# Recommendation tower: embedding lookups, pairwise dot products and a three-layer MLP

A Trainium2 kernel in raw Bass, and a series of changes to it. Each change is traced through the code, then its result is given.

The kernel handles 512 samples as four batch tiles of 128 and builds `embT`, the transposed embeddings of 27 features. Eleven features come from one-hot matmuls: the sync queue loads tables and broadcast ids, the vector and scalar engines build the one-hot chunks, and the tensor engine multiplies them. The other sixteen are indirect gathers on the pool queue into `emb`, which has three slots, and the tensor engine transposes them four at a time; each such result lands in a PSUM bank of `fill` and is copied out to `embT`. Per tile, matmuls then form the pairwise products in `gram`, the scalar and vector engines merge them into `prod`, and turns and three layers give `y_sb`. Every order between queues is an explicit semaphore wait, with `filled` counting the 27 fills in a fixed order.

## The inputs

The reference program's inputs, by name, type and shape:

~~~text
dense_ctx: float32 [512, 16]
ids: int32 [512, 27]
tbl_0: float32 [1250, 128]
tbl_1: float32 [12500, 128]
tbl_2: float32 [1250, 128]
tbl_3: float32 [1250, 128]
tbl_4: float32 [1000, 128]
tbl_5: float32 [1000, 128]
tbl_6: float32 [1000, 128]
tbl_7: float32 [12500, 128]
tbl_8: float32 [12500, 128]
tbl_9: float32 [125000, 128]
tbl_10: float32 [1000, 128]
tbl_11: float32 [1250, 128]
tbl_12: float32 [12500, 128]
tbl_13: float32 [12500, 128]
tbl_14: float32 [1000, 128]
tbl_15: float32 [1250, 128]
tbl_16: float32 [12500, 128]
tbl_17: float32 [1250, 128]
tbl_18: float32 [1000, 128]
tbl_19: float32 [1250, 128]
tbl_20: float32 [12500, 128]
tbl_21: float32 [12500, 128]
tbl_22: float32 [1000, 128]
tbl_23: float32 [1000, 128]
tbl_24: float32 [1000, 128]
tbl_25: float32 [1250, 128]
tbl_26: float32 [1250, 128]
W_top1: float32 [367, 512]
b_top1: float32 [512]
W_top2: float32 [512, 256]
b_top2: float32 [256]
W_top3: float32 [256, 1]
~~~

## The kernel

This version passes the check below.

~~~python
import numpy as np
import concourse.bass as bass
from concourse import mybir
from contextlib import ExitStack
B = 512
F = 27
D = 128
ND = 16
H1, H2 = 512, 256
P = 128
T = B // P
SLOT = 32
GS = P // SLOT
GROUPS = P // GS
UNIT = 8
GB = 3
HS = 2
HM = HS * SLOT
HN = HS * F
UNITS = GROUPS // UNIT
BANK = 512
HALF = (F - 1) // 2
MERGED = HALF + 1
TURNED = HALF * SLOT
ROWS = HALF * F + HALF
KC = 3
KL = ROWS - (KC - 1) * P
assert 0 < KL and KL + ND <= P
CR = 125
CA = CR // 16 * 16
ROWS_OH = {4: 1000, 5: 1000, 6: 1000, 0: 1250, 10: 1000, 14: 1000, 18: 1000, 2: 1250, 22: 1000, 23: 1000, 24: 1000}
ONEHOT = list(ROWS_OH)
X = len(ONEHOT)
CHS = [r // CR for r in ROWS_OH.values()]
CHM = max(CHS)
KINDS = sorted(set(CHS))
ACT_CS = [1 if ch == KINDS[0] else 2 for ch in CHS]
DVE_CS = [ch - a for ch, a in zip(CHS, ACT_CS)]
NT = 4
GATHERED = [f for f in range(F) if f not in ONEHOT]
NG = len(GATHERED)
assert NG % 2 == 0
ORDER = ONEHOT + GATHERED
TRANS = 4
TG = [(a, min(a + TRANS, NG)) for a in range(0, NG, TRANS)]
NTG = len(TG)
EB = 3
MC = H1 // P
MC2 = H2 // P
WARM = 11
TURN_BUSY = 2
BETWEEN = [0, 1, 1, 0, 1, 1, 1, 1, 1, 1, 1]
EARLY_TR = sum(BETWEEN)
assert len(BETWEEN) == X
def fill_order():
    groups = [("tr", t, g) for t in range(T) for g in range(NTG)]
    order = []
    for n in range(X):
        order.append(("oh", n))
        order += groups[:BETWEEN[n]]
        groups = groups[BETWEEN[n]:]
    return order + groups
def tower(nc, ids, ids_t, dense_t, tbls, w1, w2, cols, pick, y):
    fp32, i32 = mybir.dt.float32, mybir.dt.int32
    ALU = mybir.AluOpType
    ACT = mybir.ActivationFunctionType
    FILLS = fill_order()
    FILL_NO = {w: i for i, w in enumerate(FILLS)}
    EARLY = FILLS[:X + EARLY_TR]
    def bank(i):
        return i % 4 if i < len(EARLY) else i % 2
    def before(i):
        return next((j for j in range(i - 1, -1, -1) if bank(j) == bank(i)), None)
    def taker(i):
        return "act" if i < len(EARLY) or i % 2 else "dve"
    def taken_of(i):
        return sum(taker(j) == taker(i) for j in range(i + 1))
    with ExitStack() as ctx:
        def sb(name, shape, dt=fp32):
            return ctx.enter_context(nc.sbuf_tensor(name, shape, dt))
        def pb(name, shape):
            return ctx.enter_context(nc.psum_tensor(name, shape, fp32))
        def sem(name):
            return ctx.enter_context(nc.semaphore(name))
        ids_sb = sb("ids_sb", [P, T, F], i32)
        ids_bc = sb("ids_bc", [P, NT, B], i32)
        table = sb("table", [CR, NT, CHM * D])
        onehot = sb("onehot", [CR, 2, CHM, B])
        row_int = sb("row_int", [P, len(KINDS), CHM], i32)
        row_nos = sb("row_nos", [P, len(KINDS), CHM])
        emb = sb("emb", [P, EB, NG, D])
        embT = sb("embT", [P, T, P, SLOT])
        ident = sb("ident", [P, P])
        prod = sb("prod", [P, 2, GROUPS, MERGED])
        pairs = sb("pairs", [P, 2, TURNED])
        pairsT = sb("pairsT", [P, T, KC, P])
        pick_sb = sb("pick_sb", [P, 3, MERGED], i32)
        w1_sb = sb("w1_sb", [P, KC, H1])
        w2_sb = sb("w2_sb", [P, MC, H2])
        cols_sb = sb("cols_sb", [P, MC + 2 * MC2])
        b1_sb = cols_sb[:, 0:MC]
        b2_sb = cols_sb[:, MC:MC + MC2]
        w3_sb = cols_sb[:, MC + MC2:MC + 2 * MC2]
        h1 = sb("h1", [P, MC, P])
        h2 = sb("h2", [P, MC2, P])
        y_sb = sb("y_sb", [1, B])
        fill = pb("fill", [P, 4, BANK])
        gram = [pb(f"gram{i}", [P, BANK]) for i in range(GB)]
        gram = [g[:, 0:UNIT * HN].rearrange("p (g j) -> p g j", j=HN) for g in gram]
        layer = [fill[:, 2 + i, :] for i in range(2)]
        sums3 = pb("sums3", [1, P])[:]
        ids_in = sem("ids_in")
        idsbc_in = [sem(f"idsbc_in{n}") for n in range(X)]
        table_in = [sem(f"table_in{n}") for n in range(X)]
        w_in = sem("w_in")
        gathered = [[sem(f"gathered{t}_{k}") for k in range(NG // 2)] for t in range(T)]
        row_made = sem("row_made")
        row_ready = sem("row_ready")
        ident_zero = sem("ident_zero")
        ident_ready = sem("ident_ready")
        zeros_ready = sem("zeros_ready")
        onehot_v = sem("onehot_v")
        distance_ready = sem("distance_ready")
        onehot_a = sem("onehot_a")
        filled = sem("filled")
        taken_v = sem("taken_v")
        taken_a = sem("taken_a")
        gram_ready = sem("gram_ready")
        prod_a = sem("prod_a")
        merged = sem("merged")
        columns_ready = sem("columns_ready")
        pairs_ready = sem("pairs_ready")
        turned = sem("turned")
        pairsT_a = sem("pairsT_a")
        pairsT_v = sem("pairsT_v")
        layer1_ready = sem("layer1_ready")
        h1_a = sem("h1_a")
        h1_v = sem("h1_v")
        layer2_ready = sem("layer2_ready")
        h2_a = sem("h2_a")
        h2_v = sem("h2_v")
        layer3_ready = sem("layer3_ready")
        y_ready = sem("y_ready")
        y_out = sem("y_out")
        block = ctx.enter_context(nc.Block())
        @block.sync
        def _(sp):
            def load_onehot(n):
                f = ONEHOT[n]
                if n >= NT:
                    sp.wait_ge(filled, FILL_NO[("oh", n - NT)] + 1)
                sp.dma_start(ids_bc[:, n % NT, :], ids_t[f:f + 1, :].broadcast_to([P, B])).then_inc(idsbc_in[n], 16)
                rows = tbls[f].rearrange("(p c) d -> p (c d)", c=CHS[n])
                size = CHS[n] * D
                sp.dma_start(table[0:CA, n % NT, 0:size], rows[0:CA]).then_inc(table_in[n], 16)
                sp.dma_start(table[CA:CR, n % NT, 0:size], rows[CA:CR]).then_inc(table_in[n], 16)
            sp.dma_start(ids_sb[:], ids.rearrange("(t p) f -> p t f", p=P)).then_inc(ids_in, 16)
            for n in range(NT):
                load_onehot(n)
            sp.dma_start(w1_sb[:], w1).then_inc(w_in, 16)
            sp.dma_start(w2_sb[:], w2.rearrange("(c p) n -> p c n", p=P)).then_inc(w_in, 16)
            sp.dma_start(cols_sb[:], cols).then_inc(w_in, 16)
            sp.dma_start(pick_sb[:], pick).then_inc(w_in, 16)
            sp.dma_start(pairsT[KL:KL + ND, :, KC - 1, :], dense_t.rearrange("n (t b) -> n t b", t=T)).then_inc(w_in, 16)
            for n in range(NT, X):
                load_onehot(n)
            sp.wait_ge(y_ready, T)
            sp.dma_start(y, y_sb[:, :]).then_inc(y_out, 16)
            sp.wait_ge(y_out, 16)
        @block.gpsimd
        def _(pool):
            for k, ch in enumerate(KINDS):
                nc.gpsimd.iota(row_int[:, k, :], pattern=[[1, CHM]], base=0, channel_multiplier=ch).then_inc(row_made, 1)
            nc.gpsimd.memset(ident[:], 0.0).then_inc(ident_zero, 1)
            pool.wait_ge(ident_zero, 1)
            nc.gpsimd.affine_select(out=ident[:], in_=ident[:], compare_op=ALU.not_equal, fill=1.0, base=0,
                                    pattern=[[-1, P]], channel_multiplier=1).then_inc(ident_ready, 1)
            pool.wait_ge(ids_in, 16)
            for t in range(T):
                for g, (a, e) in enumerate(TG):
                    if t >= EB:
                        pool.wait_ge(filled, FILL_NO[("tr", t - EB, g)] + 1)
                    for n in range(a, e):
                        if n % 2 == 0 and t * NG + n >= 4:
                            before = (t * NG + n) // 2 - 2
                            pool.wait_ge(gathered[before // (NG // 2)][before % (NG // 2)], 32)
                        f = GATHERED[n]
                        nc.gpsimd.indirect_dma_start(
                            out=emb[:, t % EB, n, :], out_offset=None, in_=tbls[f],
                            in_offset=bass.IndirectOffsetOnAxis(ap=ids_sb[:, t, f:f + 1], axis=0),
                        ).then_inc(gathered[t][n // 2], 16)
        def row_no(n, c):
            k = KINDS.index(CHS[n])
            return row_nos[0:CR, k, c:c + 1]
        def take_fill(eng, copy, taken, what):
            i = FILL_NO[what]
            eng.wait_ge(filled, i + 1)
            if what[0] == "oh":
                copy(embT[:, :, :, what[1]].rearrange("p t b -> p (t b)"), fill[:, bank(i), :]).then_inc(taken, 1)
            else:
                _, t, g = what
                a, e = TG[g]
                copy(embT[:, t, :, X + a:X + e],
                     fill[:, bank(i), 0:(e - a) * P].rearrange("p (n b) -> p b n", b=P)).then_inc(taken, 1)
        @block.vector
        def _(dve):
            def make_onehot(n):
                if n >= 2:
                    dve.wait_ge(filled, FILL_NO[("oh", n - 2)] + 1)
                dve.wait_ge(idsbc_in[n], 16)
                for c in range(DVE_CS[n]):
                    nc.vector.tensor_scalar(onehot[:, n % 2, c, :], ids_bc[0:CR, n % NT, :], row_no(n, c),
                                            None, ALU.is_equal).then_inc(onehot_v, 1)
            def take_transposes(*groups):
                for t, g in groups:
                    if taker(FILL_NO[("tr", t, g)]) == "dve":
                        take_fill(dve, nc.vector.tensor_copy, taken_v, ("tr", t, g))
            def take_products(t, u):
                i = t * UNITS + u
                dve.wait_ge(prod_a, i + 1)
                for k, col in enumerate((HALF, F, F + HALF)):
                    if k > 0:
                        dve.wait_ge(merged, 3 * i + k)
                    nc.vector.copy_predicated(prod[:, t % 2, u * UNIT:(u + 1) * UNIT, :],
                                              pick_sb[:, k, :].unsqueeze(1).broadcast_to([P, UNIT, MERGED]),
                                              gram[i % GB][:, :, col:col + MERGED]).then_inc(merged, 1)
            def turn(t):
                dve.wait_ge(merged, 3 * UNITS * (t + 1))
                if t >= 2:
                    dve.wait_ge(turned, t - 1)
                by_column = prod[:, t % 2, :, :].rearrange("p g c -> p c g")
                nc.vector.transpose(pairs[:, t % 2, :].rearrange("p (i c) -> p c i", c=HALF),
                                    by_column[:, 0:HALF, :]).then_inc(columns_ready, 1)
                dve.wait_ge(columns_ready, t + 1)
                nc.vector.transpose(pairs[:, t % 2, HALF * F:HALF * F + SLOT],
                                    by_column[:, HALF, :]).then_inc(pairs_ready, 1)
            def take_turned(t):
                dve.wait_ge(turned, t + 1)
                nc.vector.tensor_copy(pairsT[0:KL, t, KC - 1, :], layer[1][0:KL, 0:P]).then_inc(pairsT_v, 1)
            def take_layer1(t):
                dve.wait_ge(layer1_ready, 2 * t + 2)
                if t > 0:
                    dve.wait_ge(layer2_ready, 2 * t)
                for m in (2, 3):
                    nc.vector.tensor_scalar(h1[:, m, :], layer[1][:, (m - 2) * P:(m - 1) * P], b1_sb[:, m:m + 1],
                                            0.0, ALU.add, ALU.max).then_inc(h1_v, 1)
            def take_layer2(t):
                dve.wait_ge(layer2_ready, 2 * t + 2)
                if t > 0:
                    dve.wait_ge(layer3_ready, t)
                nc.vector.tensor_scalar(h2[:, 1, :], layer[1][:, 0:P], b2_sb[:, 1:2], 0.0, ALU.add,
                                        ALU.max).then_inc(h2_v, 1)
            def take_layer3(t):
                dve.wait_ge(layer3_ready, t + 1)
                nc.vector.tensor_copy(y_sb[:, t * P:(t + 1) * P].rearrange("o (g s) -> o s g", s=GS),
                                      sums3.rearrange("o (s g) -> o s g", s=GS)).then_inc(y_ready, 1)
            nc.vector.memset(embT[:, :, :, F:SLOT].rearrange("p t b s -> p (t b) s"), 0.0).then_inc(zeros_ready, 1)
            dve.wait_ge(row_made, len(KINDS))
            nc.vector.tensor_copy(row_nos[:], row_int[:]).then_inc(row_ready, 1)
            dve.wait_ge(row_ready, 1)
            for n in range(X):
                make_onehot(n)
            dve.wait_ge(w_in, 80)
            dve.wait_ge(zeros_ready, 1)
            for u in range(UNITS):
                take_products(0, u)
            turn(0)
            for u in range(UNITS):
                take_products(1, u)
            take_turned(0)
            turn(1)
            take_layer1(0)
            take_transposes((2, 1))
            take_layer2(0)
            take_transposes((2, 2))
            take_turned(1)
            take_layer3(0)
            take_layer1(1)
            take_transposes((2, 3))
            take_layer2(1)
            take_layer3(1)
            for u in range(UNITS):
                take_products(2, u)
            turn(2)
            take_transposes((3, 0))
            take_turned(2)
            take_transposes((3, 1))
            take_layer1(2)
            take_transposes((3, 2))
            take_layer2(2)
            take_layer3(2)
            take_transposes((3, 3))
            for u in range(UNITS):
                take_products(3, u)
            turn(3)
            take_turned(3)
            take_layer1(3)
            take_layer2(3)
            take_layer3(3)
        @block.scalar
        def _(act):
            def take_transposes(*groups):
                for t, g in groups:
                    if taker(FILL_NO[("tr", t, g)]) == "act":
                        take_fill(act, nc.scalar.copy, taken_a, ("tr", t, g))
            def take_products(t, u):
                i = t * UNITS + u
                act.wait_ge(gram_ready, i + 1)
                if t >= 2 and u == 0:
                    act.wait_ge(pairs_ready, t - 1)
                nc.scalar.copy(prod[:, t % 2, u * UNIT:(u + 1) * UNIT, :],
                               gram[i % GB][:, :, 0:MERGED]).then_inc(prod_a, 1)
            def take_turned(t):
                act.wait_ge(turned, t + 1)
                nc.scalar.copy(pairsT[:, t, 0:2, :],
                               layer[0][:, 0:2 * P].rearrange("p (k b) -> p k b", k=2)).then_inc(pairsT_a, 1)
            def take_layer1(t):
                act.wait_ge(layer1_ready, 2 * t + 1)
                if t > 0:
                    act.wait_ge(layer2_ready, 2 * t)
                for m in (0, 1):
                    nc.scalar.activation(h1[:, m, :], layer[0][:, m * P:(m + 1) * P], ACT.Relu,
                                         bias=b1_sb[:, m:m + 1]).then_inc(h1_a, 1)
            def take_layer2(t):
                act.wait_ge(layer2_ready, 2 * t + 1)
                if t > 0:
                    act.wait_ge(layer3_ready, t)
                nc.scalar.activation(h2[:, 0, :], layer[0][:, 0:P], ACT.Relu, bias=b2_sb[:, 0:1]).then_inc(h2_a, 1)
            def onehot_chunk(n):
                if n >= 2:
                    act.wait_ge(filled, FILL_NO[("oh", n - 2)] + 1)
                act.wait_ge(idsbc_in[n], 16)
                for c in range(DVE_CS[n], CHS[n]):
                    nc.scalar.activation(onehot[:, n % 2, c, :], ids_bc[0:CR, n % NT, :], ACT.Abs, bias=row_no(n, c),
                                         scale=-1.0).then_inc(distance_ready, 1)
                for c in range(DVE_CS[n], CHS[n]):
                    act.wait_ge(distance_ready, sum(ACT_CS[:n]) + c - DVE_CS[n] + 1)
                    chunk = onehot[:, n % 2, c, :]
                    nc.scalar.activation(chunk, chunk, ACT.Relu, bias=1.0, scale=-1.0).then_inc(onehot_a, 1)
            act.wait_ge(row_ready, 1)
            onehot_chunk(0)
            onehot_chunk(1)
            act.wait_ge(zeros_ready, 1)
            for what in EARLY:
                take_fill(act, nc.scalar.copy, taken_a, what)
                if what[0] == "oh" and what[1] + 2 < X:
                    onehot_chunk(what[1] + 2)
            act.wait_ge(w_in, 80)
            act.wait_ge(zeros_ready, 1)
            for u in range(UNITS):
                take_products(0, u)
            for u in range(UNITS):
                take_products(1, u)
            take_turned(0)
            take_layer1(0)
            take_transposes((2, 1))
            take_layer2(0)
            take_transposes((2, 2))
            take_turned(1)
            take_layer1(1)
            take_transposes((2, 3))
            take_layer2(1)
            for u in range(UNITS):
                take_products(2, u)
            take_transposes((3, 0))
            take_turned(2)
            take_transposes((3, 1))
            take_layer1(2)
            take_transposes((3, 2))
            take_layer2(2)
            take_transposes((3, 3))
            for u in range(UNITS):
                take_products(3, u)
            take_turned(3)
            take_layer1(3)
            take_layer2(3)
        @block.tensor
        def _(pe):
            def bank_free(i):
                j = before(i)
                if j is not None:
                    pe.wait_ge(taken_v if taker(j) == "dve" else taken_a, taken_of(j))
            def one_hot(n):
                i = FILL_NO[("oh", n)]
                bank_free(i)
                ch = CHS[n]
                pe.wait_ge(table_in[n], 32)
                for c in range(ch):
                    if c >= DVE_CS[n]:
                        pe.wait_ge(onehot_a, sum(ACT_CS[:n]) + c - DVE_CS[n] + 1)
                    else:
                        pe.wait_ge(onehot_v, sum(DVE_CS[:n]) + c + 1)
                    last = nc.tensor.matmul(fill[:, bank(i), :], table[:, n % NT, c * D:(c + 1) * D],
                                            onehot[:, n % 2, c, :], start=(c == 0), stop=(c == ch - 1))
                last.then_inc(filled, 1)
            def transposes(t, g):
                i = FILL_NO[("tr", t, g)]
                bank_free(i)
                a, e = TG[g]
                for k in range(a // 2, e // 2):
                    pe.wait_ge(gathered[t][k], 32)
                for n in range(a, e):
                    last = nc.tensor.transpose(fill[:, bank(i), (n - a) * P:(n - a + 1) * P], emb[:, t % EB, n, :],
                                               ident[:])
                last.then_inc(filled, 1)
            def products(t, u):
                i = t * UNITS + u
                if u == 0:
                    last_fill = max(FILL_NO[("tr", t, NTG - 1)], FILL_NO[("oh", X - 1)])
                    for j in (last_fill - 1, last_fill):
                        pe.wait_ge(taken_v if taker(j) == "dve" else taken_a, taken_of(j))
                if i >= GB:
                    pe.wait_ge(merged, 3 * (i - GB + 1))
                for g in range(UNIT):
                    for h in range(GS // HS):
                        b = (u * UNIT + g) * GS + HS * h
                        pair = embT[:, t, b:b + HS, :]
                        last = nc.tensor.matmul(gram[i % GB][HM * h:HM * (h + 1), g, :],
                                                pair.rearrange("p b s -> p (b s)"), pair[:, :, 0:F],
                                                start=True, stop=True)
                last.then_inc(gram_ready, 1)
            def turn(t):
                pe.wait_ge(pairs_ready, t + 1)
                if t == 0:
                    pe.wait_ge(taken_a, len(EARLY))
                else:
                    pe.wait_ge(h2_a, t)
                    pe.wait_ge(h2_v, t)
                for k in range(KC):
                    rows = KL if k == KC - 1 else P
                    last = nc.tensor.transpose(layer[k // 2][0:rows, k % 2 * P:(k % 2 + 1) * P],
                                               pairs[:, t % 2, k * P:k * P + rows], ident[:])
                last.then_inc(turned, 1)
            def layer1(t, ms):
                pe.wait_ge(pairsT_a, t + 1)
                pe.wait_ge(pairsT_v, t + 1)
                for m in ms:
                    for k in range(KC):
                        rows = KL + ND if k == KC - 1 else P
                        last = nc.tensor.matmul(layer[m // 2][:, m % 2 * P:(m % 2 + 1) * P],
                                                w1_sb[0:rows, k, m * P:(m + 1) * P], pairsT[0:rows, t, k, :],
                                                start=(k == 0), stop=(k == KC - 1))
                last.then_inc(layer1_ready, 1)
            def layer2(t):
                for m2 in range(MC2):
                    if m2 == 1:
                        pe.wait_ge(h1_v, 2 * t + 2)
                    for m in range(MC):
                        pe.wait_ge(h1_a if m < 2 else h1_v, 2 * t + (2 if m2 == 0 and m < 2 else m % 2 + 1))
                        last = nc.tensor.matmul(layer[m2][:, 0:P], w2_sb[:, m, m2 * P:(m2 + 1) * P], h1[:, m, :],
                                                start=(m == 0), stop=(m == MC - 1))
                    last.then_inc(layer2_ready, 1)
            def layer3(t):
                pe.wait_ge(h2_v, t + 1)
                pe.wait_ge(h2_a, t + 1)
                if t > 0:
                    pe.wait_ge(y_ready, t)
                for m2 in range(MC2):
                    last = nc.tensor.matmul(sums3, w3_sb[:, m2:m2 + 1], h2[:, m2, :],
                                            start=(m2 == 0), stop=(m2 == MC2 - 1))
                last.then_inc(layer3_ready, 1)
            def keep_busy(b, count):
                for _ in range(count):
                    nc.tensor.matmul(fill[:, b, :].rearrange("p (r c) -> p r c", r=4), ident[:],
                                     ident[:].unsqueeze(1).broadcast_to([P, 4, P]), start=True, stop=True)
            pe.wait_ge(ident_ready, 1)
            keep_busy(3, WARM)
            for what in EARLY:
                if what[0] == "oh":
                    one_hot(what[1])
                else:
                    transposes(what[1], what[2])
            pe.wait_ge(zeros_ready, 1)
            for u in range(UNITS):
                products(0, u)
            for u in range(UNITS):
                products(1, u)
            pe.wait_ge(w_in, 80)
            turn(0)
            layer1(0, (0, 1))
            layer1(0, (2, 3))
            transposes(2, 1)
            layer2(0)
            transposes(2, 2)
            turn(1)
            layer3(0)
            layer1(1, (0, 1))
            layer1(1, (2, 3))
            transposes(2, 3)
            layer2(1)
            layer3(1)
            for u in range(UNITS):
                products(2, u)
            transposes(3, 0)
            turn(2)
            transposes(3, 1)
            layer1(2, (0, 1))
            layer1(2, (2, 3))
            transposes(3, 2)
            layer2(2)
            layer3(2)
            transposes(3, 3)
            for u in range(UNITS):
                products(3, u)
            keep_busy(0, TURN_BUSY)
            turn(3)
            layer1(3, (0, 1))
            layer1(3, (2, 3))
            layer2(3)
            layer3(3)
def kernel(**inputs):
    import concourse.bacc as bacc
    from concourse.bass_utils import run_bass_kernel_spmd as run
    nc = bacc.Bacc("TRN2", target_bir_lowering=False, num_devices=1)
    arrays = {}
    def give(name, a):
        a = np.ascontiguousarray(a)
        arrays[name] = a
        return nc.dram_tensor(name, a.shape, mybir.dt.from_np(a.dtype), kind="ExternalInput").ap()
    w_top1 = np.asarray(inputs["W_top1"])
    w1 = np.zeros((KC * P, H1), w_top1.dtype)
    pick = np.zeros((GS, SLOT, 3, MERGED), np.int32)
    pick[1::HS, :, 1] = 1
    for j in range(F):
        c = j if j < HALF else j - HALF
        for i in ((j + r) % F for r in range(1, HALF + 1)):
            hi, lo = max(ORDER[i], ORDER[j]), min(ORDER[i], ORDER[j])
            w1[HALF * F + i if c == HALF else HALF * i + c] = w_top1[hi * (hi - 1) // 2 + lo]
            pick[0::HS, i, 0, c] = j >= HALF
            pick[1::HS, i, 2, c] = j >= HALF
    w1[ROWS:ROWS + ND] = w_top1[F * (F - 1) // 2:]
    w1 = w1.reshape(KC, P, H1).transpose(1, 0, 2)
    ids = give("ids_dram", inputs["ids"])
    ids_t = give("ids_t_dram", np.asarray(inputs["ids"]).T)
    dense = np.asarray(inputs["dense_ctx"]).T.reshape(ND, T, GROUPS, GS).transpose(0, 1, 3, 2)
    dense_t = give("dense_t_dram", dense.reshape(ND, B))
    tbls = [give(f"tbl_{f}_dram", inputs[f"tbl_{f}"]) for f in range(F)]
    w1 = give("w1_dram", w1)
    w2 = give("w2_dram", inputs["W_top2"])
    columns = [np.asarray(inputs[n]).reshape(-1, P) for n in ("b_top1", "b_top2", "W_top3")]
    cols = give("cols_dram", np.concatenate(columns).T)
    pick = give("pick_dram", pick.reshape(P, 3, MERGED))
    y = nc.dram_tensor("y_dram", (B, 1), mybir.dt.float32, kind="ExternalOutput").ap()
    tower(nc, ids, ids_t, dense_t, tbls, w1, w2, cols, pick, y.rearrange("b o -> o b"))
    r = run(nc, [arrays], core_ids=[0])
    return r.results[0]["y_dram"]
~~~

## The check

Each version is built for the chip and then run in the instruction-level simulator with its race detector on. The run must end, and the outputs must be finite and agree with the reference within bounds. A version can fail by a data race (a PSUM bank conflict among them), a semaphore race, a deadlock, NaN or inf, wrong values, a read of memory that it has not written, or a refusal by the build. The simulator fills memory that was never written with NaN and refuses most reads of bytes that still belong to an earlier tile.

## Change 1, to the kernel above

~~~diff
--- before.py
+++ after.py
@@ -39,7 +39,6 @@
 NT = 4
 GATHERED = [f for f in range(F) if f not in ONEHOT]
 NG = len(GATHERED)
-assert NG % 2 == 0
 ORDER = ONEHOT + GATHERED
 TRANS = 4
 TG = [(a, min(a + TRANS, NG)) for a in range(0, NG, TRANS)]
@@ -113,7 +112,7 @@
         idsbc_in = [sem(f"idsbc_in{n}") for n in range(X)]
         table_in = [sem(f"table_in{n}") for n in range(X)]
         w_in = sem("w_in")
-        gathered = [[sem(f"gathered{t}_{k}") for k in range(NG // 2)] for t in range(T)]
+        gathered = [[sem(f"gathered{t}_{g}") for g in range(NTG)] for t in range(T)]
         row_made = sem("row_made")
         row_ready = sem("row_ready")
         ident_zero = sem("ident_zero")
@@ -181,14 +180,11 @@
                     if t >= EB:
                         pool.wait_ge(filled, FILL_NO[("tr", t - EB, g)] + 1)
                     for n in range(a, e):
-                        if n % 2 == 0 and t * NG + n >= 4:
-                            before = (t * NG + n) // 2 - 2
-                            pool.wait_ge(gathered[before // (NG // 2)][before % (NG // 2)], 32)
                         f = GATHERED[n]
                         nc.gpsimd.indirect_dma_start(
                             out=emb[:, t % EB, n, :], out_offset=None, in_=tbls[f],
                             in_offset=bass.IndirectOffsetOnAxis(ap=ids_sb[:, t, f:f + 1], axis=0),
-                        ).then_inc(gathered[t][n // 2], 16)
+                        ).then_inc(gathered[t][g], 16)
         def row_no(n, c):
             k = KINDS.index(CHS[n])
             return row_nos[0:CR, k, c:c + 1]
@@ -267,8 +263,8 @@
             turn(0)
             for u in range(UNITS):
                 take_products(1, u)
+            turn(1)
             take_turned(0)
-            turn(1)
             take_layer1(0)
             take_transposes((2, 1))
             take_layer2(0)
@@ -397,8 +393,7 @@
                 i = FILL_NO[("tr", t, g)]
                 bank_free(i)
                 a, e = TG[g]
-                for k in range(a // 2, e // 2):
-                    pe.wait_ge(gathered[t][k], 32)
+                pe.wait_ge(gathered[t][g], 16 * (e - a))
                 for n in range(a, e):
                     last = nc.tensor.transpose(fill[:, bank(i), (n - a) * P:(n - a + 1) * P], emb[:, t % EB, n, :],
                                                ident[:])
~~~

The change gives each gather group one `gathered[t][g]` semaphore in place of one per pair, drops the pool queue's waits between gathers, and moves the vector engine's `turn(1)` ahead of `take_turned(0)`. Two things are to be checked: whether `16 * (e - a)` on `gathered[t][g]` is reached only when all of that group's gathers have landed, and whether `turn(1)`'s waits can be met before `take_turned(0)` has run.

`NG` is 16 and `TRANS` is 4, so `TG` holds four groups of four. The pool loop issues a group's four gathers with `.then_inc(gathered[t][g], 16)`, which gives each of the 16 semaphores 4 × 16 = 64 in all. `pe.wait_ge(gathered[t][g], 16 * (e - a))` asks for 64, the whole total, and no other line waits on these semaphores. No three of the four gathers reach it, so the count proves that all have landed.

`turn(1)` first waits for `merged` at 3 × 4 × 2 = 24. The vector queue supplies these itself, three for each of the eight `take_products` calls ahead of it. Those need `prod_a` and `gram_ready` up to 8; the scalar queue issues all eight copies before its `take_turned(0)`, and the tensor queue issues all eight `products` before `turn(0)`. The last, `i = 7`, needs `merged` at 15, which five units give.

The line `if t >= 2` skips the `turned` wait, and `columns_ready` reaches 2 from the vector's own transposes. `turn(1)` writes slot 1 of `pairs` while the tensor queue's `turn(0)` reads slot 0. None of the waits of `turn(1)` depends on `take_turned(0)`.

Verdict: it passes the check.

Result: the version passed the check.

## Change 2, to the kernel above

~~~diff
--- before.py
+++ after.py
@@ -181,9 +181,6 @@
                     if t >= EB:
                         pool.wait_ge(filled, FILL_NO[("tr", t - EB, g)] + 1)
                     for n in range(a, e):
-                        if n % 2 == 0 and t * NG + n >= 4:
-                            before = (t * NG + n) // 2 - 2
-                            pool.wait_ge(gathered[before // (NG // 2)][before % (NG // 2)], 32)
                         f = GATHERED[n]
                         nc.gpsimd.indirect_dma_start(
                             out=emb[:, t % EB, n, :], out_offset=None, in_=tbls[f],
~~~

The change removes the pool queue's waits on earlier `gathered` pairs, so that gathers are issued without a limit on how many are in flight. Two things are to be checked: whether the wait for 32 on `gathered[t][k]` in `transposes` still proves that both gathers of the pair have landed, and whether each slot of `emb` is still protected from a gather that overwrites it before its transposes have read it.

Each gather still carries `.then_inc(gathered[t][n // 2], 16)`, so a pair semaphore receives exactly two increments, 32 in all, and there are 4 × 8 of them for 64 gathers. `pe.wait_ge(gathered[t][k], 32)` asks for the whole total. However many gathers are in flight, neither one alone nor gathers of another pair can bring it to 32. The wait therefore proves both slices.

`emb` has `EB = 3` slots, so tiles 0 to 2 write 48 separate slices, and only tile 3 reuses a slot, that of tile 0. Ahead of its groups stands `pool.wait_ge(filled, FILL_NO[("tr", t - EB, g)] + 1)`, with counts 3, 5, 8 and 10. The tensor queue adds to `filled` once per fill in the order of `FILLS`, on the last matmul or transpose of each. The Trainium skill's TensorE page says matmuls complete in program order, so those counts mean that the four transposes of group `g` have read their slices.

Fills 0 to 9 use only tile 0's gathers, which the pool queue issues before it reaches these waits, so the waits can be met. `pool.wait_ge(ids_in, 16)` still precedes every gather.

Verdict: it passes the check.

Result: the version passed the check.

## Change 3, on top of change 1

~~~diff
--- before.py
+++ after.py
@@ -44,6 +44,7 @@
 TG = [(a, min(a + TRANS, NG)) for a in range(0, NG, TRANS)]
 NTG = len(TG)
 EB = 3
+AHEAD = 3
 MC = H1 // P
 MC2 = H2 // P
 WARM = 11
@@ -180,6 +181,9 @@
                     if t >= EB:
                         pool.wait_ge(filled, FILL_NO[("tr", t - EB, g)] + 1)
                     for n in range(a, e):
+                        if n >= AHEAD:
+                            ahead = (n - AHEAD) // TRANS
+                            pool.wait_ge(gathered[t][ahead], 16 * (n - AHEAD - TG[ahead][0] + 1))
                         f = GATHERED[n]
                         nc.gpsimd.indirect_dma_start(
                             out=emb[:, t % EB, n, :], out_offset=None, in_=tbls[f],
~~~

The change adds `AHEAD = 3` and makes the pool queue wait, before gather `n` of a batch tile, for a count on the group semaphore of gather `n - AHEAD`. Two things are to be checked: whether each count awaited on `gathered[t][ahead]` can be reached only by the gathers it is meant to cover, and whether those gathers are always issued before the pool queue waits for them.

All four gathers of a group add 16 to one semaphore, `gathered[t][g]`. Before gather `n = 3` of tile 0, `ahead` is (3 − 3) // 4 = 0 and the awaited count is 16 × (0 − 0 + 1) = 16. The pool queue has by then issued gathers 0, 1 and 2 with no wait between them, and each adds 16 to `gathered[0][0]`. Any of the three can bring the first 16, and the value can stand at up to 48 when the wait passes. The Trainium skill's DMA page says that increments of DMAs in flight on one semaphore mix in just this way. The count does not name gather 0, which is a semaphore race at this first wait.

The second place holds: gather `n - AHEAD` and those before it in its group stand earlier on the same queue, so every awaited count can be reached.

On a chip the early pass would do no harm. The wait only paces the queue, gather `n` reads nothing that gather `n - 3` writes, and `transposes` still waits for 64. The detector's rule is broken all the same.

Verdict: it fails with a semaphore race.

Result: the version failed with a semaphore race.

~~~text
SemaphoreRace: Pool (I-122) waits for semaphore $124 gathered0_0 >= 16, which can be met by Pool (I-113) (incremented it to 16) and also by Pool (I-119) (incremented it to 48): on hardware the wait may pass after either.
~~~
